# A change to a kernel

A Trainium2 kernel in raw Bass. Each change is traced through the code before it is run; then its result is given, and at the end why.

## The inputs

From the reference program:

~~~python
kernel_name = 'mk_decoder_postln_d1_seqx_r8_f287f1'
~~~

The reference program's inputs, by name, type and shape:

~~~text
x: float32 [32, 64, 128]
ctx_1024: float32 [32, 64, 128]
L0_attn_wq_sem: float32 [128, 64]
L0_attn_wk_sem: float32 [128, 64]
L0_attn_wq_geo: float32 [128, 64]
L0_attn_wk_geo: float32 [128, 64]
L0_attn_wv: float32 [128, 128]
L0_attn_wo: float32 [128, 128]
L0_attn_k_sem_null: float32 [64]
L0_attn_k_geo_null: float32 [64]
L0_attn_v_null: float32 [128]
L0_xattn_Wq: float32 [128, 128]
L0_xattn_bq: float32 [128]
L0_xattn_Wk: float32 [128, 128]
L0_xattn_bk: float32 [128]
L0_xattn_Wv: float32 [128, 128]
L0_xattn_bv: float32 [128]
L0_xattn_Wo: float32 [128, 128]
L0_xattn_bo: float32 [128]
L0_ffn_W1: float32 [8, 128, 512]
L0_ffn_b1: float32 [8, 512]
L0_ffn_W2: float32 [8, 512, 128]
L0_ffn_b2: float32 [8, 128]
L0_ffn_Wr: float32 [128, 8]
L0_ffn_br: float32 [8]
~~~

## The kernel

This version passes the check below. Parts that the changes do not touch are left out, as marked.

~~~python
from contextlib import ExitStack
import numpy as np
import concourse.bass as bass
from concourse import mybir
ALU = mybir.AluOpType
ACT = mybir.ActivationFunctionType
AX = mybir.AxisListType
F32 = mybir.dt.float32
BF16 = mybir.dt.bfloat16
I32 = mybir.dt.int32
U32 = mybir.dt.uint32
P = 128
B, T, D = 32, 64, 128
H, HD = 16, 8
E, F = 8, 512
NT = B * T // P
BPT = P // T
EPS = 1e-5
STRIPS, HPS = 4, 4
FC = F // P
SLOTS = (NT * P + E * (P - 1)) // P
# ... lines 22 to 25 left out
WROW = F + FC
SCALE = 0.5
RING = 6
PAIR = 2 * (HD + 1)
KW = T + 1
EXT = D + E
UCOLS = E + 2 * BPT * 4
# ... lines 33 to 41 left out
NCONST = _at
FIRST_CONSTS, SECOND_CONSTS = COL["center"][0], COL["tap_of"][0]
def routed_at(t):
    return max(t + 2, 5 + t // 2)
class Group:
    def __init__(self, n, first, size):
        self.n, self.first, self.size = n, first, size
# ... lines 49 to 54 stand in the diff
GROUPS = [Group(0, 0, 4), Group(1, 4, 4), Group(2, 8, 2), Group(3, 10, 2), Group(4, 12, 2), Group(5, 14, 2)]
# ... lines 56 to 64 stand in the diff
    def __init__(self, c, i=None, U=1):
        self.c, self.i, self.U = c, i, U
        self.n = c if i is None else i * U + c
    def __add__(self, k):
        return Tile(self.c + k, self.i, self.U)
    def ring(self, size):
        return self.c % size
    def turn(self, size):
        return self.c // size if self.i is None else self.i * (self.U // size) + self.c // size
# ... lines 74 to 80 left out
def decoder_layer(nc, a, out):
    with ExitStack() as ctx:
        def sb(name, shape, dt=F32):
            return ctx.enter_context(nc.sbuf_tensor(name, shape, dt))
        def sem(name):
            return ctx.enter_context(nc.semaphore(name))
        rows_dram = nc.dram_tensor("token_rows", (E * REGION + P, ROW), F32, kind="Internal").ap()
        ps = ctx.enter_context(nc.psum_tensor("ps", [P, 8, 512], F32))
        consts = sb("consts", [P, NCONST])
        cb = sb("cb", [P, 3 * P + KW + 4 * E], BF16)
        ones_f = sb("ones_f", [P, T])
        zero_col, exp_first = sb("zero_col", [P, 1]), sb("exp_first", [P, 1])
        wqk, wv, wo = sb("wqk", [P, 256]), sb("wv", [P, P]), sb("wo", [P, P])
        xattn_w = sb("xattn_w", [P, 4, P])
        cols = sb("cols", [P, 5])
        vnull_bc, woT = sb("vnull_bc", [P, P]), sb("woT", [P, P])
        wr, br_bc = sb("wr", [P, E]), sb("br_bc", [P, E])
        w1, w2 = sb("w1", [P, RING, WROW]), sb("w2", [P, E * FC * D])
        b2_bc = sb("b2_bc", [P, E * D])
        x_all, ctxT = sb("x_all", [P, NT, D]), sb("ctxT", [P, B * T])
        pad_rows = sb("pad_rows", [P, PAD_ROWS, ROW])
        token_ids = sb("token_ids", [P, NT], I32)
        def const(name, parts=P):
            lo, hi = COL[name]
            return consts[0:parts, lo:hi]
# ... lines 106 to 115 left out
        routed = sb("routed", [P, NT, UCOLS])
# ... lines 117 to 126 left out
        x1, y2 = sb("x1", [P, NT, D + UCOLS]), sb("y2", [P, NT, EXT])
        stats, mv = sb("stats", [P, NT, 6]), sb("mv", [P, NT, 2])
        square_sum = sb("square_sum", [P, NT])
        var_eps, rstd, shift = sb("var_eps", [P, 2, NT]), sb("rstd", [P, 2, NT]), sb("shift", [P, NT])
        sumT, skT = sb("sumT", [P, B]), sb("skT", [P, B])
        w_max, w_rec, w_sum = sb("w_max", [P, NT]), sb("w_rec", [P, NT]), sb("w_sum", [P, NT])
        w_tok, w_taps = sb("w_tok", [P, NT, 8]), sb("w_taps", [P, 4, 8, 8])
        w_perm, w_norm = sb("w_perm", [P, NT, 8]), sb("w_norm", [P, NT, 8])
        circ, cw = sb("circ", [P, NT, P]), sb("cw", [P, NT, EXT])
# ... lines 136 to 143 left out
        e_f, e_i = sb("e_f", [P, SLOTS]), sb("e_i", [P, SLOTS], I32)
        gelu_first = sb("gelu_first", [P, 1])
        g_rows = sb("g_rows", [P, RING, ROW])
        z_token = sb("z_token", [P, RING, 1], I32)
        gxT, gelT = sb("gxT", [P, 2, P]), sb("gelT", [P, 2, F])
# ... lines 149 to 155 stand in the diff
            attn_ready attnT_done attnT_ready wo_done wo_used stats_ready
            folds1_done folds1_ready folds2_done folds2_ready wvo_ready ctx_sums sk_done bq_ready sk_ready sk_taps_ready
            x_route_done x_route_ready a_route_done a_route_ready bias_done bias_ready
            cw_done cw_taken cw_ready ranks_in
            routed_done routed_ready agg_ready eps_ready rstd_ready shift_ready x1_ready scaled_ready
            mean_done m_max m_sub m_exp m_sum m_rec taps_ready perm_ready wnorm_ready circ_ready
# ... lines 162 to 175 left out
        class SlotValues:
            def __init__(self, eng, name, table, highest):
                self.eng, self.table, self.highest = eng, table, highest
                self.regs = [eng.alloc_register(f"{name}{r}") for r in range(RING)]
            def load(self, first, n=RING):
                regs = [self.regs[(first.c + k) % RING] for k in range(n)]
                self.eng.reg_load(regs, self.table[0:1, bass.ds(first.n, n)])
            def of(self, t):
                return nc.snap(self.regs[t.ring(RING)], min_val=0, max_val=self.highest)
# ... lines 185 to 187 left out
        w1_in = [S[f"w1_in{r}"] for r in range(RING)]
        strips_ps = ps[:, 0:STRIPS, 0:HPS * KW].rearrange("p s (h k) -> p s h k", k=KW)
        turned_ps = ps[:, 4, :]
        wo_ps, routed_ps = ps[:, 5, 256:384], ps[:, 5, 384:512]
        attn_ps, free6 = ps[:, 6, 0:H * (HD + 1)], ps[:, 6, 144:512]
        qkT_ps, v_ps, attnT_ps = ps[:, 7, 0:256], ps[:, 7, 256:384], ps[:, 7, 384:512]
        counts_ps = ps[:, 2, 0:E]
        def proj_ps(t):
# ... lines 196 to 208 stand in the diff
            def load_x(k):
                lo, hi = X_LOADS[k]
                sp.dma_start(xT[:, lo:hi, :], a["xT"][:, lo * P:hi * P].rearrange("d (t p) -> d t p", p=P)).then_inc(S[f"x_in{k}"], 16)
# ... lines 212 to 229 stand in the diff
            sp.dma_start(br_bc[:, :], a["br"].partition_broadcast(P)).then_inc(S["router_in"], 16)
            sp.dma_start(token_ids[:, :], a["token_ids"]).then_inc(S["ids_in"], 16)
            def fill_region(e):
                region = rows_dram[e * REGION:(e + 1) * REGION, :].rearrange("(p k) w -> p k w", k=PAD_ROWS)
                sp.dma_start(region, pad_rows[:, :, :]).then_inc(S["pads_in"], 16)
            sp.wait_ge(S["pads_made"], 2)
            sp.dma_start(rows_dram[E * REGION:, :], pad_rows[:, 0, :]).then_inc(S["pads_in"], 16)
            for e in range(E):
                fill_region(e)
            sp.dma_start(w2[:, :], a["w2"]).then_inc(S["ffn_in"], 16)
            sp.dma_start(b2_bc[:, :], a["b2"].partition_broadcast(P)).then_inc(S["ffn_in"], 16)
            slot_rows = SlotValues(sp, "row", row_at, E * REGION)
            slot_experts = SlotValues(sp, "w1_of", e_i, E - 1)
            def load_rows(t, static):
                r = t.ring(RING)
                if not static or t.c >= RING:
                    sp.wait_ge(S["token_taken"], t.n - (RING - 1))
                sp.dma_start(g_rows[:, r, :], rows_dram[bass.ds(slot_rows.of(t), P), :]).then_inc(gathered[r], 16)
            def load_w1(t, static):
                r = t.ring(RING)
# ... lines 250 to 266 stand in the diff
                slot_experts.load(Tile(RING, i, RING))
                for c in range(RING, 2 * RING):
                    load_rows(Tile(c, i, RING), False)
                    load_w1(Tile(c, i, RING), False)
# ... lines 271 to 277 left out
        def _(pool):
# ... lines 279 to 283 left out
            def k_blocks(t):
# ... lines 285 to 288 left out
                nc.gpsimd.tensor_tensor(k4[:, r, :, :, 0:T], src, m, ALU.mult).then_inc(S["k4_ready"], 1)
            def null_values(t):
# ... lines 291 to 294 left out
                nc.gpsimd.tensor_tensor(null_v[:, r, :].rearrange("p (h w) -> p h w", w=HD + 1),
                                        null_e[:, r, :].unsqueeze(2).to_broadcast([P, H, HD + 1]),
                                        vnull[:, :].rearrange("p (h w) -> p h w", w=HD + 1), ALU.mult).then_inc(S["null_v_ready"], 1)
# ... lines 298 to 308 stand in the diff
                pool.wait_ge(S["eps2_ready"], g.n + 1)
                nc.gpsimd.tensor_tensor(rstd[:, 1, g.span], var_eps[:, 1, g.span], const("minus_half")[:, g.span], ALU.pow).then_inc(S["rstd2_ready"], 1)
            def context_bias(c):
# ... lines 312 to 333 stand in the diff
                pool.wait_ge(S["x2_ready"], g.first + g.size)
                for t in g.tiles:
                    pool.indirect_dma_start(out=rows_dram, out_offset=bass.IndirectOffsetOnAxis(ap=slots[:, t:t + 1], axis=0),
                                            in_=rows[:, t, :], in_offset=None, bounds_check=E * REGION - 1,
                                            oob_is_err=False).then_inc(S["scattered"], 16)
            nc.gpsimd.memset(pad_rows[:, :, 0:D + 1], 0.0).then_inc(S["pads_made"], 1)
            nc.gpsimd.memset(pad_rows[:, :, D + 1:D + 2].bitcast(I32), NO_TOKEN).then_inc(S["pads_made"], 1)
            rope_add(0)
            rope_add(1)
            pool.wait_ge(S["consts_in"], 16)
# ... lines 344 to 346 left out
            k_blocks(2)
            pool.wait_ge(S["vnull_ready"], 1)
# ... lines 349 to 364 stand in the diff
                    pool.wait_ge(S["wvo_ready"], 1)
                if 2 <= t and CHUNK * (t - 2) < NT:
                    context_bias(t - 2)
                if t == 3:
# ... lines 369 to 380 stand in the diff
                pool.wait_ge(S["z_eps"], turn)
                nc.gpsimd.tensor_tensor(z_rstd[:, r, 1:2], z_rstd[:, r, 0:1], const("minus_half")[:, 0:1], ALU.pow).then_inc(S["z_rs"], 1)
# ... lines 383 to 398 left out
        def _(pe):
            def project(t):
                pe.wait_ge(x_in[t], 16)
                if t >= 3:
                    pe.wait_ge(S["rope_b_done"], t)
                if t >= 7:
                    pe.wait_ge(S["wo_used"], t - 6)
                nc.tensor.matmul(proj_ps(t), xT[:, t, :], wqk[:, :], start=True, stop=True).then_inc(S["proj_done"], 1)
# ... lines 407 to 449 left out
            def mix_values(t):
                r = t % 2
                pe.wait_ge(S["probsT_ready"], t * 2 + 2)
                pe.wait_ge(S["v_ready"], t + 1)
                for c in range(8):
                    for b in range(BPT):
                        at = PAIR * (8 * b + c)
                        last = nc.tensor.matmul(ps[b * T:(b + 1) * T, 6, PAIR * c:PAIR * (c + 1)], probsT[:, r, c, b * T:(b + 1) * T],
                                                v_blocks[:, t % 4, at:at + PAIR], start=True, stop=True)
                last.then_inc(S["attn_done"], 1)
            def turn_attn(t):
                pe.wait_ge(S["attn_ready"], t + 1)
# ... lines 462 to 465 left out
            def project_out(t):
                pe.wait_ge(S["attnT_ready"], t + 1)
                if t >= 1:
                    pe.wait_ge(S["wo_used"], t)
                pe.wait_ge(S["rope_b_done"], min(t + 6, NT))
                nc.tensor.matmul(wo_ps, attnT[:, t, :], wo[:, :], start=True, stop=True).then_inc(S["wo_done"], 1)
# ... lines 472 to 478 stand in the diff
                nc.tensor.matmul(free6[:, 264:264 + E], const("center"), wr[:, :], start=True, stop=True).then_inc(S["folds1_done"], 1)
            def centered_folds():
                center_wr = consts[:, COL["center"][0]:COL["wr_room"][1]]
                pe.wait_ge(S["folds1_ready"], 4)
                nc.tensor.matmul(free6[:, 0:EXT], wvoT[:, :], center_wr, start=True, stop=True)
                nc.tensor.matmul(free6[:, EXT:2 * EXT], bvo_col[:, 0:1].to_broadcast([P, P]), center_wr, start=True, stop=True)
                nc.tensor.matmul(free6[:, 2 * EXT:2 * EXT + E], woT[:, :], const("wr_room"), start=True, stop=True).then_inc(S["folds2_done"], 1)
            def context_keys():
                pe.wait_ge(S["ctx_sums"], 4)
                pe.wait_ge(S["folds2_ready"], 2)
                nc.tensor.matmul(free6[:, 0:B], xattn_w[:, 1, :], sumT[:, :], start=True, stop=True).then_inc(S["sk_done"], 1)
            def route_of_x():
                pe.wait_ge(S["sk_taps_ready"], 1)
                nc.tensor.matmul(free6[:, 0:256], wqc[:, :], sk_taps[:, :, :].rearrange("p b c -> p (b c)"), start=True, stop=True).then_inc(S["x_route_done"], 1)
            def route_of_attn():
                pe.wait_ge(S["x_route_ready"], 1)
                nc.tensor.matmul(free6[:, 0:256], woT[:, :], x_route[:, :, E:], start=True, stop=True).then_inc(S["a_route_done"], 1)
# ... lines 496 to 509 left out
            def route(tiles):
                pe.wait_ge(S["x_route_ready"], 1)
                pe.wait_ge(S["a_route_ready"], 1)
                for k, t in enumerate(tiles):
                    out_t = routed_ps[:, k * UCOLS:(k + 1) * UCOLS]
                    nc.tensor.matmul(out_t, attnT[:, t, :], a_route[:, t, :], start=True, stop=False)
                    last = nc.tensor.matmul(out_t, xT[:, t, :], x_route[:, t, :], start=False, stop=True)
                last.then_inc(S["routed_done"], 1)
            def means(g):
                if alone(g.ready + 1):
                    pe.wait_ge(S["m_sub"], g.n)
                pe.wait_ge(S["bias_ready"], 1)
                out_g = mean_ps(g)
                nc.tensor.matmul(out_g, ident, mean_bias[:, g.span, :].rearrange("p t c -> p (t c)"), start=True, stop=False, skip_group_check=True)
                pe.wait_ge(S["scaled_ready"], g.n + 1)
                for b in range(BPT):
                    rows_b = slice(b * T, (b + 1) * T)
                    last = nc.tensor.matmul(out_g[rows_b, :], ones_f[rows_b, :], x1[rows_b, g.span, EXT + 8 * b:EXT + 8 * b + 8],
# ... lines 528 to 534 stand in the diff
                for j, t in enumerate(range(g.part(k).start, g.part(k).stop)):
# ... lines 536 to 542 stand in the diff
                last = nc.tensor.matmul(out_g, ones_b, region_b[:, 0:E * g.size], start=True, stop=False, skip_group_check=True)
                for t in range(g.first):
                    last = nc.tensor.matmul(out_g, ones_b, onehot[:, t:t + 1, :].to_broadcast([P, g.size, E]),
                                            start=False, stop=True, skip_group_check=True)
                if g is LAST:
# ... lines 548 to 552 left out
                for s in range(1, g.size):
                    last = nc.tensor.matmul(out_g[:, E * s:], ones_b, oh[:, 0:E * (g.size - s)], start=False, stop=True, skip_group_check=True)
                last.then_inc(S["ranks_done"], 1)
                if g is LAST:
# ... lines 557 to 574 stand in the diff
            project(1)
            pe.wait_ge(S["consts_in"], 16)
            pe.wait_ge(S["wv_in"], 16)
            turn_qk(0)
            project(2)
# ... lines 580 to 585 left out
            for t in range(STEPS):
# ... lines 587 to 590 left out
                if t + 1 < NT:
                    scores(t + 1)
# ... lines 593 to 600 stand in the diff
                    centered_folds()
                if t == 2:
                    context_keys()
                if t == 3:
                    route_of_x()
                if t == 4:
                    route_of_attn()
                if t == 5:
# ... lines 609 to 621 stand in the diff
                    turn_probs(t, 0)
                if t + 3 < NT:
# ... lines 624 to 643 stand in the diff
                return ps[:, 6 + r, 0:D]
            def hT_ps(r, c):
                return ps[:, 2 * r + c // 2, (c % 2) * P:(c % 2 + 1) * P]
            def turn_rows(t):
                pe.wait_ge(gathered[t.ring(RING)], (t.turn(RING) + 1) * 16)
                nc.tensor.transpose(gxT_ps(t.ring(2)), g_rows[:, t.ring(RING), 0:D], ident).then_inc(S["gxT_done"], 1)
            def up(t):
                r, q = t.ring(2), t.ring(RING)
                pe.wait_ge(S["gxT_ready"], t.n + 1)
                pe.wait_ge(w1_in[q], (t.turn(RING) + 1) * 16)
# ... lines 654 to 699 left out
        def _(act):
            def copy(o, i):
# ... lines 702 to 710 stand in the diff
                                     ACT.Exp, scale=SCALE).then_inc(S["probsT_ready"], 1)
            def take_attnT(t):
# ... lines 713 to 733 left out
            def first_norm(g):
                act.wait_ge(S["shift_ready"], g.n + 1)
                for t in g.tiles:
                    nc.scalar.activation(x1[:, t, 0:D], y_all[:, t, :], ACT.Identity, scale=rstd[:, 0, t:t + 1],
                                         bias=shift[:, t:t + 1]).then_inc(S["x1_ready"], 1)
            def square_sums(g, k, ready, count):
                act.wait_ge(S[ready], count)
                for t in range(g.part(k).start, g.part(k).stop):
                    nc.scalar.activation(rows[:, t, 0:D], y2[:, t, 0:D], ACT.Square, accum_out=square_sum[:, t:t + 1]).then_inc(S["squared"], 1)
            def second_norm(g):
                act.wait_ge(S["rstd2_ready"], g.n + 1)
                for t in g.tiles:
                    nc.scalar.activation(rows[:, t, 0:D], y2[:, t, 0:D], ACT.Identity, scale=rstd[:, 1, t:t + 1]).then_inc(S["x2_ready"], 1)
            def exp_means(g):
                act.wait_ge(S["m_sub"], g.n + 1)
                nc.scalar.activation(w_tok[:, g.span, :], w_tok[:, g.span, :], ACT.Exp).then_inc(S["m_exp"], 1)
            def exp_logits(g):
                act.wait_ge(S["ld_ready"], g.n + 1)
                nc.scalar.activation(lex[:, g.span, :], lg[:, g.span, :], ACT.Exp).then_inc(S["lex_ready"], 1)
# ... lines 753 to 755 left out
            null_weights(0)
            take_qv(2)
# ... lines 758 to 767 stand in the diff
                    take_probsT(t, 0)
                if t + 3 < NT:
                    take_qv(t + 3)
                if t < NT:
# ... lines 772 to 786 stand in the diff
            def gelu(t):
                r, q = t.ring(2), t.ring(RING)
# ... lines 789 to 806 left out
        def _(dve):
# ... lines 808 to 850 left out
            def residual(t):
                dve.wait_ge(S["wo_done"], t + 1)
                dve.wait_ge(S["proj_done"], min(t + 7, NT))
                v.tensor_tensor(y_all[:, t, :], wo_ps, x_all[:, t, :], ALU.add).then_inc(S["wo_used"], 1)
                dve.wait_ge(S["wo_used"], t + 1)
                v.bn_stats(stats[:, t, :], y_all[:, t, :]).then_inc(S["stats_ready"], 1)
            v.memset(zero_col[:, :], 0.0).then_inc(S["zero_made"], 1)
# ... lines 858 to 863 left out
            dve.wait_ge(S["consts_in"], 16)
            rope(0)
            v.tensor_copy(ident_b, ident)
# ... lines 867 to 883 stand in the diff
                v.tensor_copy(const("wr_room"), free6[:, 264:264 + E]).then_inc(S["folds1_ready"], 1)
            def centered_folds():
                dve.wait_ge(S["folds2_done"], 1)
                dve.wait_ge(S["folds1_ready"], 4)
                v.tensor_copy(wvo[:, :], free6[:, 0:EXT])
                v.tensor_copy(bvo[:, :], free6[:, EXT:2 * EXT]).then_inc(S["wvo_ready"], 1)
                v.tensor_copy(a_route[:, :, 0:E], free6[:, 2 * EXT:2 * EXT + E].unsqueeze(1).to_broadcast([P, NT, E])).then_inc(S["folds2_ready"], 1)
                v.tensor_copy(x_route[:, :, 0:E], const("wr_room").unsqueeze(1).to_broadcast([P, NT, E])).then_inc(S["folds2_ready"], 1)
            def context_sums(c):
                span = slice(c * B // 4, (c + 1) * B // 4)
                dve.wait_ge(S["ctxT_in"], 16)
                v.tensor_reduce(sumT[:, span], ctxT[:, :].rearrange("p (b k) -> p b k", k=T)[:, span, :], AX.X, ALU.add).then_inc(S["ctx_sums"], 1)
            def context_keys():
                v.tensor_scalar(cols[:, 1:3], cols[:, 1:3], float(T), None, ALU.mult).then_inc(S["bq_ready"], 1)
                dve.wait_ge(S["bq_ready"], 1)
                dve.wait_ge(S["sk_done"], 1)
                v.tensor_scalar(skT[:, :], free6[:, 0:B], cols[:, 2:3], 1.0 / (H * T), ALU.add, ALU.mult).then_inc(S["sk_ready"], 1)
# ... lines 901 to 905 left out
                v.tensor_copy(x_route[:, :, E:], free6[:, 0:256].rearrange("p (t c) -> p t c", c=16)).then_inc(S["x_route_ready"], 1)
            def route_of_attn():
                dve.wait_ge(S["a_route_done"], 1)
                v.tensor_copy(a_route[:, :, E:], free6[:, 0:256].rearrange("p (t c) -> p t c", c=16)).then_inc(S["a_route_ready"], 1)
            def query_bias():
                dve.wait_ge(S["bias_done"], 1)
                v.tensor_copy(mean_bias[:, :, :], free6[:, 0:128].rearrange("p (t c) -> p t c", c=8)).then_inc(S["bias_ready"], 1)
            def take_routed(t):
                tiles = routed_in(t)
                v.tensor_copy(routed[:, tiles[0]:tiles[-1] + 1, :], routed_ps[:, 0:UCOLS * len(tiles)].rearrange("p (t c) -> p t c", c=UCOLS)).then_inc(S["routed_ready"], 1)
# ... lines 916 to 924 left out
            def subtract_mean_max(g):
                dve.wait_ge(S["mean_done"], g.n + 1)
                mean = mean_ps(g).rearrange("p (t c) -> p t c", c=8)
                v.tensor_reduce(w_max[:, g.span], mean, AX.X, ALU.max).then_inc(S["m_max"], 1)
                dve.wait_ge(S["m_max"], g.n + 1)
                v.tensor_tensor(w_tok[:, g.span, :], mean, w_max[:, g.span].unsqueeze(2).to_broadcast([P, g.size, 8]),
                                ALU.subtract).then_inc(S["m_sub"], 1)
            def weight_sums(g):
                dve.wait_ge(S["m_exp"], g.n + 1)
                v.tensor_reduce(w_sum[:, g.span], w_tok[:, g.span, :], AX.X, ALU.add).then_inc(S["m_sum"], 1)
                dve.wait_ge(S["m_sum"], g.n + 1)
                v.reciprocal(w_rec[:, g.span], w_sum[:, g.span]).then_inc(S["m_rec"], 1)
            def permute(g):
                dve.wait_ge(S["taps_ready"], g.n + 1)
                v.tensor_reduce(w_perm[:, g.span, :], w_taps[:, 0:g.size, :, :], AX.X, ALU.add).then_inc(S["perm_ready"], 1)
            def second_sum(g, k, done, count, ready):
                dve.wait_ge(S[done], count)
                dve.wait_ge(S["x1_ready"], g.first + g.size)
                dve.wait_ge(S["scaled_ready"], g.n + 1)
                tiles = g.part(k)
                v.tensor_tensor(y2[:, tiles, :], mix_ps(g, k).rearrange("p (t d) -> p t d", d=EXT), x1[:, tiles, 0:EXT],
                                ALU.add).then_inc(S[ready], 1)
            def choose(g):
                shape = [P, g.size, E]
# ... lines 949 to 955 left out
                for t in g.tiles:
                    v.scalar_tensor_tensor(eqr[:, t, :], lg[:, t, :], lmax[:, t:t + 1], const("rev8"), ALU.is_equal, ALU.mult).then_inc(S["eqr_ready"], 1)
                dve.wait_ge(S["eqr_ready"], g.first + g.size)
                v.tensor_reduce(first[:, g.span], eqr_g, AX.X, ALU.max).then_inc(S["first_ready"], 1)
                dve.wait_ge(S["first_ready"], g.n + 1)
                v.tensor_tensor(onehot[:, g.span, :], eqr_g, first[:, g.span].unsqueeze(2).to_broadcast(shape), ALU.is_equal).then_inc(S["onehot_ready"], 1)
                v.tensor_tensor(lg_g, lg_g, top.unsqueeze(2).to_broadcast(shape), ALU.subtract).then_inc(S["ld_ready"], 1)
            def gates(g):
                dve.wait_ge(S["lex_ready"], g.n + 1)
                v.tensor_reduce(lsum[:, g.span], lex[:, g.span, :], AX.X, ALU.add).then_inc(S["lsum_ready"], 1)
                dve.wait_ge(S["lsum_ready"], g.n + 1)
                v.reciprocal(rows[:, g.span, D:D + 1].squeeze(2), lsum[:, g.span]).then_inc(S["gate_ready"], 1)
            def place(g):
                dve.wait_ge(S["ranks_done"], g.n + 1)
# ... lines 970 to 997 stand in the diff
                    v.memset(ones_f[:, :], 1.0)
                    v.memset(ones_b, 1.0)
                    v.tensor_copy(region_b.rearrange("p (t e) -> p t e", e=E), const("region_part").unsqueeze(1).to_broadcast([P, 4, E])).then_inc(S["ranks_in"], 1)
# ... lines 1001 to 1007 stand in the diff
                    weight_folds()
                if t == 1:
# ... lines 1010 to 1013 left out
                    route_of_x()
                if t == 4:
# ... lines 1016 to 1029 stand in the diff
                    dve.wait_ge(S["routed_done"], t - routed_at(0) + 1)
                if 2 <= t < NT + 2:
                    residual(t - 2)
                if routed_in(t):
                    take_routed(t)
                for g in due(t, 0):
# ... lines 1036 to 1047 stand in the diff
            dve.wait_ge(S["counts_done"], 1)
            chained(v.tensor_copy(cnt[:, :], counts_ps))
            chained(v.tensor_tensor(over[:, :, :], cnt[:, :].unsqueeze(2).to_broadcast([P, E, 16]),
                                    const("thresholds").unsqueeze(1).to_broadcast([P, E, 16]), ALU.is_gt))
# ... lines 1052 to 1064 left out
            v.tensor_scalar(e_i[:, :], e_f[:, :], float(E - 1), None, ALU.min).then_inc(S["e_ready"], 1)
# ... lines 1066 to 1171 left out
~~~

## The check

Each version is built for the chip and then run in the instruction-level simulator with its race detector on. The run must end, and the outputs must be finite and agree with the reference within bounds. A version can fail by a data race, a semaphore race, a deadlock, NaN or inf, wrong values, a read of memory that it has not written, or a refusal by the build. The simulator fills memory that was never written with NaN and refuses most reads of bytes that still belong to an earlier tile.

## Change 1, to the kernel above

~~~diff
--- before.py
+++ after.py
@@ -49,6 +49,7 @@
         self.tiles, self.span = range(first, first + size), slice(first, first + size)
         self.ready = routed_at(first + size - 1)
         self.parts = (size + 1) // 2
+        self.more = self.parts - 1
         self.wide_before = 0
     def part(self, k):
         return slice(self.first + 2 * k, min(self.first + 2 * k + 2, self.first + self.size))
@@ -56,9 +57,13 @@
 for _g in GROUPS[1:]:
     _g.wide_before = GROUPS[_g.n - 1].wide_before + (GROUPS[_g.n - 1].parts > 1)
 LAST = GROUPS[-1]
-STEPS = LAST.ready + 7
+STEPS = LAST.ready + LAST.more + 6
 def due(step, lag):
     return [g for g in GROUPS if g.ready + lag == step]
+def due_mixed(step, lag):
+    return [g for g in GROUPS if g.ready + 2 + g.more + lag == step]
+def wide(groups):
+    return [g for g in groups if g.more]
 def routed_in(step):
     return [t for t in range(NT) if routed_at(t) == step]
 class Tile:
@@ -149,7 +154,7 @@
         z, z_stats, z_mv, z_rstd = sb("z", [P, 2, D]), sb("z_stats", [P, 2, 6]), sb("z_mv", [P, 2, 2]), sb("z_rstd", [P, 2, 2])
         z_out = sb("z_out", [P, RING, D])
         S = {name: sem(name) for name in """
-            wqk_in consts_in center_in late_consts_in router_in weights_in wv_in attn_in x_in0 x_in1 x_in2 x_in3 x_in4 x_in5 x_in6
+            wqk_in consts_in center_in late_consts_in router_in weights_in wv_in cols_in vnull_in wo_in x_in0 x_in1 x_in2 x_in3 x_in4 x_in5 x_in6
             x_all_in ctxT_in ffn_in ids_in pads_made pads_in zero_made mask_ready blocks_clear blocks_zero knull_ready vnull_ready
             proj_done rope_b_done rope_done v_done qkT_ready k4_ready
             v_ready null_e_ready scored used0 used1 max_ready probsT_done probsT_ready null_v_ready attn_done attn_w attn_r
@@ -196,13 +201,36 @@
             return ps[:, {1: 6, 2: 4}.get(t, 5), 0:256]
         def alone(step):
             return step >= NT
+        def late(g):
+            return alone(g.ready + 1)
         def mean_ps(g):
             return ps[:, 0, 0:8 * g.size] if alone(g.ready + 1) else free6[:, 272:272 + 8 * g.size]
         def mix_ps(g, k):
             n = EXT * (g.part(k).stop - g.part(k).start)
-            return ps[:, 1, 0:n] if alone(g.ready + 3) else free6[:, 0:n]
+            return ps[:, 1, 0:n] if alone(g.ready + 2) else free6[:, 0:n]
         def ranks_ps(g):
-            return ps[:, 3, 0:E * g.size] if alone(g.ready + 6) else free6[:, 304:304 + E * g.size]
+            return ps[:, 3, 0:E * g.size] if alone(g.ready + 4 + g.more) else free6[:, 304:304 + E * g.size]
+        def scale_routed(eng, ops, g):
+            eng.wait_ge(S["rstd_ready"], g.n + 1)
+            eng.wait_ge(S["routed_ready"], g.ready - routed_at(0) + 1)
+            ops.tensor_tensor(x1[:, g.span, D:], routed[:, g.span, :], rstd[:, 0, g.span].unsqueeze(2).to_broadcast([P, g.size, UCOLS]),
+                              ALU.mult).then_inc(S["scaled_ready"], 1)
+        def taps(eng, ops, g):
+            eng.wait_ge(S["m_exp"], g.n + 1)
+            shape = [P, g.size, 8, 8]
+            ops.tensor_tensor(w_taps[:, 0:g.size, :, :], w_tok[:, g.span, :].unsqueeze(2).to_broadcast(shape),
+                              const("tap_of").rearrange("p (r c) -> p r c", c=8).unsqueeze(1).to_broadcast(shape),
+                              ALU.mult).then_inc(S["taps_ready"], 1)
+        def circulants(eng, ops, g):
+            eng.wait_ge(S["perm_ready"], g.n + 1)
+            eng.wait_ge(S["m_rec"], g.n + 1)
+            ops.tensor_tensor(w_norm[:, g.span, :], w_perm[:, g.span, :],
+                              w_rec[:, g.span].unsqueeze(2).to_broadcast([P, g.size, 8]), ALU.mult).then_inc(S["wnorm_ready"], 1)
+            eng.wait_ge(S["wnorm_ready"], g.n + 1)
+            shape = [P, g.size, 16, 8]
+            ops.tensor_tensor(circ[:, g.span, :].rearrange("p t (a r) -> p t a r", r=8),
+                              const("band").rearrange("p (a r) -> p a r", r=8).unsqueeze(1).to_broadcast(shape),
+                              w_norm[:, g.span, :].unsqueeze(2).to_broadcast(shape), ALU.mult).then_inc(S["circ_ready"], 1)
         block = ctx.enter_context(nc.Block())
         @block.sync
         def _(sp):
@@ -212,18 +240,20 @@
             load_x(0)
             sp.dma_start(wqk[:, :], a["wqk"]).then_inc(S["wqk_in"], 16)
             sp.dma_start(consts[:, 0:FIRST_CONSTS], a["consts"][:, 0:FIRST_CONSTS]).then_inc(S["consts_in"], 16)
+            sp.dma_start(wv[:, :], a["wv"]).then_inc(S["wv_in"], 16)
             load_x(1)
-            sp.dma_start(wv[:, :], a["wv"]).then_inc(S["wv_in"], 16)
+            sp.dma_start(cols[:, :], a["cols"]).then_inc(S["cols_in"], 16)
             load_x(2)
-            sp.dma_start(cols[:, :], a["cols"]).then_inc(S["attn_in"], 16)
-            sp.dma_start(vnull_bc[:, :], a["v_null"].partition_broadcast(P)).then_inc(S["attn_in"], 16)
+            sp.dma_start(vnull_bc[:, :], a["v_null"].partition_broadcast(P)).then_inc(S["vnull_in"], 16)
             load_x(3)
-            sp.dma_start(wo[:, :], a["wo"]).then_inc(S["attn_in"], 16)
+            sp.dma_start(wo[:, :], a["wo"]).then_inc(S["wo_in"], 16)
             sp.dma_start(xattn_w[:, :, :], a["xattn_w"]).then_inc(S["weights_in"], 16)
+            sp.dma_start(consts[:, FIRST_CONSTS:SECOND_CONSTS], a["consts"][:, FIRST_CONSTS:SECOND_CONSTS]).then_inc(S["center_in"], 16)
             sp.dma_start(wr[:, :], a["wr"]).then_inc(S["weights_in"], 16)
-            sp.dma_start(consts[:, FIRST_CONSTS:SECOND_CONSTS], a["consts"][:, FIRST_CONSTS:SECOND_CONSTS]).then_inc(S["center_in"], 16)
+            sp.dma_start(woT[:, :], a["woT"]).then_inc(S["weights_in"], 16)
             load_x(4)
-            sp.dma_start(woT[:, :], a["woT"]).then_inc(S["weights_in"], 16)
+            sp.dma_start(ctxT[:, :], a["ctxT"]).then_inc(S["ctxT_in"], 16)
+            sp.dma_start(x_all[:, :, :], a["x"].rearrange("(t p) d -> p t d", p=P)).then_inc(S["x_all_in"], 16)
             sp.dma_start(consts[:, SECOND_CONSTS:], a["consts"][:, SECOND_CONSTS:]).then_inc(S["late_consts_in"], 16)
             load_x(5)
             load_x(6)
@@ -250,17 +280,11 @@
                 if not static or t.c >= RING:
                     sp.wait_ge(S["gel_ready"], (t.n - (RING - 1)) * 2)
                 sp.dma_start(w1[:, r, :], a["w1"][bass.ds(slot_experts.of(t) * P, P), :]).then_inc(w1_in[r], 16)
-            sp.wait_ge(S["e_ready"], 1)
-            slot_experts.load(Tile(0))
-            for n in range(3):
-                load_w1(Tile(n), True)
             sp.wait_ge(S["row_at_ready"], 1)
             slot_rows.load(Tile(0))
             sp.wait_ge(S["scattered"], 16 * NT)
             for n in range(RING):
                 load_rows(Tile(n), True)
-            for n in range(3, RING):
-                load_w1(Tile(n), True)
             n0 = (SLOTS - RING) // RING
             with sp.Fori(0, n0) as i:
                 slot_rows.load(Tile(RING, i, RING))
@@ -298,11 +322,6 @@
             def inverse_std(g):
                 pool.wait_ge(S["eps_ready"], g.n + 1)
                 nc.gpsimd.tensor_tensor(rstd[:, 0, g.span], var_eps[:, 0, g.span], const("minus_half")[:, g.span], ALU.pow).then_inc(S["rstd_ready"], 1)
-            def scale_routed(g):
-                pool.wait_ge(S["rstd_ready"], g.n + 1)
-                pool.wait_ge(S["routed_ready"], g.ready - routed_at(0) + 1)
-                nc.gpsimd.tensor_tensor(x1[:, g.span, D:], routed[:, g.span, :], rstd[:, 0, g.span].unsqueeze(2).to_broadcast([P, g.size, UCOLS]),
-                                        ALU.mult).then_inc(S["scaled_ready"], 1)
             def second_inverse_std(g):
                 pool.wait_ge(S["squared"], g.first + g.size)
                 nc.gpsimd.tensor_scalar(var_eps[:, 1, g.span], square_sum[:, g.span], 1.0 / D, EPS, ALU.mult, ALU.add).then_inc(S["eps2_ready"], 1)
@@ -312,22 +331,6 @@
                 pool.wait_ge(S["cw_taken"], c + 1)
                 cw_c = cw[:, CHUNK * c:min(CHUNK * c + CHUNK, NT), :]
                 nc.gpsimd.tensor_tensor(cw_c, cw_c, bvo[:, :].unsqueeze(1).to_broadcast(list(cw_c.shape)), ALU.add).then_inc(S["cw_ready"], 1)
-            def taps(g):
-                pool.wait_ge(S["m_exp"], g.n + 1)
-                shape = [P, g.size, 8, 8]
-                nc.gpsimd.tensor_tensor(w_taps[:, 0:g.size, :, :], w_tok[:, g.span, :].unsqueeze(2).to_broadcast(shape),
-                                        const("tap_of").rearrange("p (r c) -> p r c", c=8).unsqueeze(1).to_broadcast(shape),
-                                        ALU.mult).then_inc(S["taps_ready"], 1)
-            def circulants(g):
-                pool.wait_ge(S["perm_ready"], g.n + 1)
-                pool.wait_ge(S["m_rec"], g.n + 1)
-                nc.gpsimd.tensor_tensor(w_norm[:, g.span, :], w_perm[:, g.span, :],
-                                        w_rec[:, g.span].unsqueeze(2).to_broadcast([P, g.size, 8]), ALU.mult).then_inc(S["wnorm_ready"], 1)
-                pool.wait_ge(S["wnorm_ready"], g.n + 1)
-                shape = [P, g.size, 16, 8]
-                nc.gpsimd.tensor_tensor(circ[:, g.span, :].rearrange("p t (a r) -> p t a r", r=8),
-                                        const("band").rearrange("p (a r) -> p a r", r=8).unsqueeze(1).to_broadcast(shape),
-                                        w_norm[:, g.span, :].unsqueeze(2).to_broadcast(shape), ALU.mult).then_inc(S["circ_ready"], 1)
             def scatter(g):
                 pool.wait_ge(S["slots_ready"], g.n + 1)
                 pool.wait_ge(S["gate_ready"], g.n + 1)
@@ -349,16 +352,22 @@
             for t in range(STEPS):
                 for g in due(t, 1):
                     inverse_std(g)
-                for g in due(t, 5):
+                for g in due_mixed(t, 1):
                     second_inverse_std(g)
                 if t + 3 < NT:
                     rope_add(t + 3)
                 for g in due(t, 1):
-                    scale_routed(g)
+                    if not late(g):
+                        scale_routed(pool, nc.gpsimd, g)
                 if t < NT:
                     null_values(t)
                 for g in due(t, 2):
-                    taps(g)
+                    if not late(g):
+                        circulants(pool, nc.gpsimd, g)
+                if t == GROUPS[0].ready + GROUPS[0].more + 5:
+                    pool.wait_ge(S["pads_in"], 16 * (E + 1))
+                for g in due_mixed(t, 3):
+                    scatter(g)
                 if t + 3 < NT:
                     k_blocks(t + 3)
                 if t == 2:
@@ -369,12 +378,9 @@
                     pool.wait_ge(S["late_consts_in"], 16)
                     pool.wait_ge(S["ids_in"], 16)
                     nc.gpsimd.tensor_copy(rows[:, :, D + 1:D + 2].bitcast(I32).squeeze(2), token_ids[:, :])
-                for g in due(t, 2):
-                    circulants(g)
-                if t == GROUPS[0].ready + 6:
-                    pool.wait_ge(S["pads_in"], 16 * (E + 1))
-                for g in due(t, 6):
-                    scatter(g)
+                for g in due(t, 1):
+                    if not late(g):
+                        taps(pool, nc.gpsimd, g)
             def deviation(t):
                 r = t.ring(2)
                 turn = count_first(pool, t.n + 1)
@@ -472,7 +478,7 @@
             def weight_folds():
                 pe.wait_ge(S["weights_in"], 48)
                 pe.wait_ge(S["center_in"], 16)
-                pe.wait_ge(S["attn_in"], 48)
+                pe.wait_ge(S["cols_in"], 16)
                 nc.tensor.matmul(free6[:, 0:128], xattn_w[:, 3, :], xattn_w[:, 2, :], start=True, stop=True)
                 nc.tensor.matmul(free6[:, 128:256], xattn_w[:, 0, :], const("center"), start=True, stop=True)
                 nc.tensor.matmul(free6[:, 256:257], xattn_w[:, 3, :], cols[:, 3:4], start=True, stop=True)
@@ -528,7 +534,7 @@
                                             start=False, stop=True, skip_group_check=True)
                 last.then_inc(S["mean_done"], 1)
             def mix_context(g, k, done):
-                if alone(g.ready + 3):
+                if alone(g.ready + 2):
                     pe.wait_ge(S["y2_a_ready"], g.n)
                 pe.wait_ge(S["cw_ready"], -(-(g.first + g.size) // CHUNK))
                 pe.wait_ge(S["circ_ready"], g.n + 1)
@@ -536,7 +542,7 @@
                     last = nc.tensor.matmul(mix_ps(g, k)[:, j * EXT:(j + 1) * EXT], circ[:, t, :], cw[:, t, :], start=True, stop=True)
                 last.then_inc(S[done], 1)
             def ranks(g):
-                if alone(g.ready + 6):
+                if alone(g.ready + 4 + g.more):
                     pe.wait_ge(S["ranks_taken"], g.n)
                 pe.wait_ge(S["ranks_in"], 1)
                 out_g = ranks_ps(g)
@@ -557,18 +563,16 @@
                     for t in g.tiles:
                         last = nc.tensor.matmul(counts_ps, ones_b, onehot[:, t, :], start=False, stop=(t == NT - 1))
                     last.then_inc(S["counts_done"], 1)
-            def second_turn_read(t):
+            def sixth_bank_read(t):
+                if 1 <= t < NT + 1:
+                    pe.wait_ge(S["attn_ready"], t)
                 for g in due(t, 1):
                     pe.wait_ge(S["m_sub"], g.n + 1)
-                for g in due(t, 3):
+                for g in due(t, 2):
                     pe.wait_ge(S["y2_a_ready"], g.n + 1)
-            def first_turn_read(t):
-                if 1 <= t < NT + 1:
-                    pe.wait_ge(S["attn_ready"], t)
-                for g in due(t, 4):
-                    if g.parts > 1:
-                        pe.wait_ge(S["y2_b_ready"], g.wide_before + 1)
-                for g in due(t, 6):
+                for g in wide(due(t, 3)):
+                    pe.wait_ge(S["y2_b_ready"], g.wide_before + 1)
+                for g in due_mixed(t, 2):
                     pe.wait_ge(S["ranks_taken"], g.n + 1)
             pe.wait_ge(S["wqk_in"], 16)
             project(0)
@@ -593,8 +597,9 @@
                 if t == 0:
                     pe.wait_ge(S["rope_b_done"], 3)
                 if t <= NT:
-                    second_turn_read(t - 1)
-                    first_turn_read(t - 1)
+                    sixth_bank_read(t - 1)
+                if 1 <= t < NT + 1:
+                    mix_values(t - 1)
                 if t == 0:
                     weight_folds()
                 if t == 1:
@@ -609,13 +614,24 @@
                     query_bias()
                 if t == 6:
                     pe.wait_ge(S["bias_ready"], 1)
-                for g in due(t, 6):
+                for g in due_mixed(t, 2):
                     ranks(g)
-                for g in due(t, 4):
-                    if g.parts > 1:
-                        mix_context(g, 1, "mix_b_done")
-                if 1 <= t < NT + 1:
-                    mix_values(t - 1)
+                for g in wide(due(t, 3)):
+                    mix_context(g, 1, "mix_b_done")
+                for g in due(t, 2):
+                    mix_context(g, 0, "mix_a_done")
+                for g in due(t, 1):
+                    means(g)
+                if t == 2:
+                    pe.wait_ge(S["wo_in"], 16)
+                if routed_in(t - 1):
+                    pe.wait_ge(S["routed_ready"], t - routed_at(0))
+                if 2 <= t < NT + 2:
+                    project_out(t - 2)
+                if routed_in(t):
+                    route(routed_in(t))
+                if t + 4 < NT:
+                    project(t + 4)
                 if t < NT:
                     if 2 <= t and CHUNK * (t - 2) < NT:
                         pe.wait_ge(S["cw_taken"], t - 1)
@@ -624,20 +640,6 @@
                     turn_qk(t + 3)
                 if t < NT:
                     turn_probs(t, 1)
-                if routed_in(t - 1):
-                    pe.wait_ge(S["routed_ready"], t - routed_at(0))
-                if 2 <= t < NT + 2:
-                    project_out(t - 2)
-                if routed_in(t):
-                    route(routed_in(t))
-                if t + 4 < NT:
-                    project(t + 4)
-                if not alone(t) and (due(t, 1) or due(t, 3)):
-                    first_turn_read(t)
-                for g in due(t, 1):
-                    means(g)
-                for g in due(t, 3):
-                    mix_context(g, 0, "mix_a_done")
             def gxT_ps(r):
                 return ps[:, 4 + r, 0:P]
             def y_ps(r):
@@ -702,9 +704,6 @@
                 return nc.scalar.activation(o, i, ACT.Copy)
             act.wait_ge(S["zero_made"], 1)
             nc.scalar.activation(exp_first[:, :], zero_col[:, :], ACT.Exp)
-            act.wait_ge(S["consts_in"], 16)
-            act.dma_start(ctxT[:, :], a["ctxT"]).then_inc(S["ctxT_in"], 16)
-            act.dma_start(x_all[:, :, :], a["x"].rearrange("(t p) d -> p t d", p=P)).then_inc(S["x_all_in"], 16)
             def take_probsT(t, half):
                 act.wait_ge(S["probsT_done"], t * 2 + 1 + half)
                 nc.scalar.activation(probsT[:, t % 2, 4 * half:4 * half + 4, :].rearrange("p a b -> p (a b)"), turned_ps,
@@ -758,10 +757,14 @@
             for t in range(STEPS):
                 if 2 <= t < NT + 2:
                     take_attnT(t - 2)
+                for g in due_mixed(t, 2):
+                    exp_logits(g)
+                    if g is LAST:
+                        nc.scalar.activation(gelu_first[:, :], zero_col[:, :], ACT.Gelu)
                 for g in due(t, 2):
-                    exp_means(g)
-                for g in due(t, 6):
-                    exp_logits(g)
+                    first_norm(g)
+                for g in due_mixed(t, 1):
+                    second_norm(g)
                 if 2 <= t and CHUNK * (t - 2) < NT:
                     take_context(t - 2)
                 if t < NT:
@@ -772,15 +775,19 @@
                     take_probsT(t, 1)
                 if t + 1 < NT:
                     null_weights(t + 1)
+                for g in due(t, 1):
+                    exp_means(g)
                 for g in due(t, 2):
-                    first_norm(g)
-                for g in due(t, 5):
-                    second_norm(g)
-                for g in due(t, 4):
                     square_sums(g, 0, "y2_a_ready", g.n + 1)
-                    if g.parts > 1:
-                        square_sums(g, 1, "y2_b_ready", g.wide_before + 1)
-            nc.scalar.activation(gelu_first[:, :], const("minus_half")[:, 0:1], ACT.Gelu)
+                for g in wide(due(t, 3)):
+                    square_sums(g, 1, "y2_b_ready", g.wide_before + 1)
+            act.wait_ge(S["e_ready"], 1)
+            slot_experts = SlotValues(act, "first_w1_of", e_i, E - 1)
+            slot_experts.load(Tile(0))
+            def load_w1(t):
+                act.dma_start(w1[:, t.c, :], a["w1"][bass.ds(slot_experts.of(t) * P, P), :]).then_inc(w1_in[t.c], 16)
+            for n in range(RING):
+                load_w1(Tile(n))
             def take_rows(t):
                 act.wait_ge(S["gxT_done"], t.n + 1)
                 copy(gxT[:, t.ring(2), :], ps[:, 4 + t.ring(2), 0:P]).then_inc(S["gxT_ready"], 1)
@@ -867,17 +874,18 @@
             v.memset(causal_b[:, T:KW], 0.0)
             v.tensor_copy(causal_b[:, 0:T], const("causal")).then_inc(S["mask_ready"], 1)
             rope(1)
-            dve.wait_ge(S["attn_in"], 48)
+            dve.wait_ge(S["cols_in"], 16)
             v.tensor_scalar(k4[:, :, :, :, T].rearrange("p r b h -> p (r b) h"), const("strip_head").unsqueeze(1).to_broadcast([P, 2 * BPT, HPS]),
                             cols[:, 0:1], None, ALU.mult).then_inc(S["knull_ready"], 1)
             rope(2)
             vnull_h = vnull[:, :].rearrange("p (h w) -> p h w", w=HD + 1)
             v.memset(vnull_h[:, :, HD], 1.0)
+            dve.wait_ge(S["vnull_in"], 16)
             v.tensor_copy(vnull_h[:, :, 0:HD], vnull_bc[:, :].rearrange("p (h w) -> p h w", w=HD)).then_inc(S["vnull_ready"], 1)
             subtract_max(0)
             def weight_folds():
                 dve.wait_ge(S["folds1_done"], 1)
-                dve.wait_ge(S["attn_in"], 48)
+                dve.wait_ge(S["cols_in"], 16)
                 v.tensor_copy(wvoT[:, :], free6[:, 0:128]).then_inc(S["folds1_ready"], 1)
                 v.tensor_copy(wqc[:, :], free6[:, 128:256]).then_inc(S["folds1_ready"], 1)
                 v.tensor_tensor(bvo_col[:, :], free6[:, 256:257], cols[:, 4:5], ALU.add).then_inc(S["folds1_ready"], 1)
@@ -970,28 +978,27 @@
                 v.tensor_tensor(slot_f[:, g.span, :], ranks_ps(g).rearrange("p (t e) -> p t e", e=E), onehot[:, g.span, :], ALU.mult).then_inc(S["ranks_taken"], 1)
                 dve.wait_ge(S["ranks_taken"], g.n + 1)
                 v.tensor_reduce(slots[:, g.span], slot_f[:, g.span, :], AX.X, ALU.max).then_inc(S["slots_ready"], 1)
-            def first_turn_written(t):
-                for g in due(t, 6):
-                    dve.wait_ge(S["ranks_done"], g.n + 1)
-                for g in due(t, 4):
-                    if g.parts > 1:
-                        dve.wait_ge(S["mix_b_done"], g.wide_before + 1)
+            def sixth_bank_written(t):
                 if 1 <= t < NT + 1:
                     dve.wait_ge(S["attn_done"], t)
-            def second_turn_written(t):
+                for g in due_mixed(t, 2):
+                    dve.wait_ge(S["ranks_done"], g.n + 1)
+                for g in wide(due(t, 3)):
+                    dve.wait_ge(S["mix_b_done"], g.wide_before + 1)
+                for g in due(t, 2):
+                    dve.wait_ge(S["mix_a_done"], g.n + 1)
                 for g in due(t, 1):
                     dve.wait_ge(S["mean_done"], g.n + 1)
-                for g in due(t, 3):
-                    dve.wait_ge(S["mix_a_done"], g.n + 1)
             for t in range(STEPS):
+                for g in due(t, 2):
+                    if not late(g):
+                        weight_sums(g)
+                        permute(g)
+                for g in due(t, 1):
+                    if late(g):
+                        scale_routed(dve, v, g)
                 if t + 3 < NT:
                     rope(t + 3)
-                if not alone(t - 1):
-                    second_turn_written(t - 1)
-                for g in due(t, 2):
-                    subtract_mean_max(g)
-                for g in due(t, 4):
-                    second_sum(g, 0, "mix_a_done", g.n + 1, "y2_a_ready")
                 if t == 2:
                     dve.wait_ge(S["late_consts_in"], 16)
                     v.tensor_copy(tri_b, const("earlier"))
@@ -1001,7 +1008,7 @@
                 if t + 1 < NT:
                     subtract_max(t + 1)
                 if not alone(t):
-                    first_turn_written(t)
+                    sixth_bank_written(t)
                 if 1 <= t < NT + 1:
                     normalize(t - 1)
                 if t == 0:
@@ -1016,14 +1023,14 @@
                     route_of_attn()
                 if t == 5:
                     query_bias()
-                for g in due(t, 6):
+                for g in due(t, 1):
+                    subtract_mean_max(g)
+                for g in due(t, 2):
+                    second_sum(g, 0, "mix_a_done", g.n + 1, "y2_a_ready")
+                for g in wide(due(t, 3)):
+                    second_sum(g, 1, "mix_b_done", g.wide_before + 1, "y2_b_ready")
+                for g in due_mixed(t, 2):
                     place(g)
-                for g in due(t, 4):
-                    if g.parts > 1:
-                        second_sum(g, 1, "mix_b_done", g.wide_before + 1, "y2_b_ready")
-                for g in due(t, 2):
-                    weight_sums(g)
-                    permute(g)
                 if t == 2:
                     dve.wait_ge(S["x_all_in"], 16)
                 if routed_in(t):
@@ -1036,12 +1043,18 @@
                     variance(g)
                 for g in due(t, 1):
                     shifts(g)
-                for g in due(t, 6):
+                for g in due_mixed(t, 2):
                     gates(g)
                 if t == 5:
                     dve.wait_ge(S["router_in"], 16)
-                for g in due(t, 5):
+                for g in due_mixed(t, 1):
                     choose(g)
+                for g in due(t, 1):
+                    if late(g):
+                        weight_sums(g)
+                        taps(dve, v, g)
+                        permute(g)
+                        circulants(dve, v, g)
                 if t < 2:
                     context_sums(2 * t)
                     context_sums(2 * t + 1)
~~~

### Trace

1. Hunks in order.
   - Group gains `more`. `STEPS` becomes `LAST.ready + LAST.more + 6`, and `due_mixed` and `wide` are new.
   - Semaphore `attn_in` splits into `cols_in`, `vnull_in` and `wo_in`.
   - `mix_ps` and `ranks_ps` change their `alone` thresholds. `scale_routed`, `taps` and `circulants` move out with an engine argument.
   - SP: loads are reordered, and `ctxT` and `x_all` come from ACT's queue. The first six w1 loads and the `e_ready` wait leave SP.
   - Pool: late groups are dropped, and taps, circulants and scatter move.
   - PE: `weight_folds` waits on `cols_in`. The two bank 6 turns merge into `sixth_bank_read`. `mix_values` moves to the head of the step, and means, mix and ranks follow it.
   - ACT: exp, norm, square and `gelu_first` are reordered, and six w1 loads are added.
   - DVE: `cols_in` and `vnull_in` waits, `sixth_bank_written`, reordered stages, and late groups' work on DVE.

2. Schedule. `ready` is 6, 9, 11, 13, 15, 17 and `more` is 1, 1, 0, 0, 0, 0. `STEPS` is 23, so steps are 0 to 22. Lag 1 falls at 7, 10, 12, 14, 16, 18, lag 2 at 8, 11, 13, 15, 17, 19, and wide lag 3 at 9 and 12. `due_mixed` lag 1 gives 10, 13, 14, 16, 18, 20, lag 2 gives 11, 14, 15, 17, 19, 21, and lag 3 gives 12, 15, 16, 18, 20, 22. The last scatter is at 22, inside the loop. The pads wait `t == GROUPS[0].ready + GROUPS[0].more + 5` is 12, the first scatter's step, and stands before it.

3. Split of `attn_in`. Is any reader left without its load? `cols` is read by PE in `weight_folds` after `cols_in` 16, and by DVE for `k4` after the same wait. `vnull_bc` is read after `dve.wait_ge(S["vnull_in"], 16)`. `wo` is first read by `project_out(0)` at t=2, after `pe.wait_ge(S["wo_in"], 16)`. `woT` still counts in `weights_in` 48. Each printed read has its wait.

4. w1 loads. ACT waits `e_ready` 1, loads its own registers and issues six loads to `w1_in[0..5]`. SP's loop load to slot r waits `gel_ready >= (t.n - 5) * 2`. That follows `up` having waited for the first 16 on that slot, so the two increments of one semaphore are separated. SP now reads `e_i` in `slot_experts.load(Tile(RING, i, RING))` after `row_at_ready` only. The line that increments `row_at_ready` is left out, so its order against `e_ready` cannot be settled here.

5. Late groups. Groups 4 and 5 have `ready + 1` of 16 and 18. Scale runs on DVE at 16 and 18, and its `rstd_ready` comes from Pool's `inverse_std` in the same step. That needs `eps_ready` from an earlier step's `variance`, as the printed order suggests. DVE's chain `weight_sums`, `taps`, `permute`, `circulants` at 16 waits `m_exp` 5, which ACT gives at its lag 1 after `m_sub`, and `m_sub` is earlier in the same DVE step. No cycle appears.

6. Bank 6 in later steps. `attn_ps` is bank 6 columns 0:144 and `free6` is columns 144:512 of the same bank. PE at step 8: `sixth_bank_read(7)` waits `attn_ready` 7 and `m_sub` 1, then `mix_values(7)` and `mix_context(G0, 0)` write. DVE at step 8 waits `attn_done` 8 and `mix_a_done` 1 before `normalize(7)`. So DVE reads only once every group matmul PE writes there in that step is done. At 15 DVE also waits `ranks_done` 3 and `mix_a_done` 4. At 16 PE writes only `mix_values(15)` to bank 6, since group 4's means use bank 0. These steps are sound.

7. Bank 6 in steps 1 to 5. PE also writes `free6` in `centered_folds` (t=1), `context_keys` (2), `route_of_x` (3), `route_of_attn` (4) and `query_bias` (5). Before the change these calls stood ahead of `mix_values(t - 1)`, so `attn_done` t covered them. Now `mix_values(t - 1)` comes first and they come after it. Does `sixth_bank_written` cover them? Its lines wait on `attn_done`, `ranks_done`, `mix_b_done`, `mix_a_done` and `mean_done`. None is for `folds2_done`, `sk_done` or `x_route_done`.

8. Run t=1 by hand.
   - PE: `sixth_bank_read(0)` waits nothing, as `1 <= 0` is false and no group is due. `mix_values(0)` writes `ps[..., 6, 0:144]` and its last matmul raises `attn_done` to 1. Next is `centered_folds`: `pe.wait_ge(S["folds1_ready"], 4)`, then `nc.tensor.matmul(free6[:, 0:EXT], ...)` and two more, in bank 6 on all quadrants.
   - `folds1_ready` reaches 4 in DVE's `weight_folds` at t=0, before DVE's step 1, so that wait says nothing about `normalize(0)`.
   - DVE at t=1: `dve.wait_ge(S["attn_done"], 1)` passes, and `normalize(0)` takes the attention result from bank 6. Its body is left out, but `sixth_bank_read` waits on `attn_ready` as the sign that this read is over. Only afterwards does DVE's `centered_folds` wait `folds2_done` 1.

9. Could another wait order them? DVE ahead of `normalize(0)` in step 1 has `rope(4)`, whose `project(4)` is in PE step 0, and `subtract_max(2)`, whose `scores(2)` is issued before `mix_values(0)`. Neither follows `centered_folds`. On PE's side, `attn_ready` 1 is awaited only in `sixth_bank_read(1)`, at step 2. So DVE's reads and PE's three matmuls start from the same event with nothing between them.

10. Step 2 repeats it: `context_keys` waits `ctx_sums` 4 and `folds2_ready` 2, both from DVE step 1, while `normalize(1)` is in DVE step 2. In step 3 `sk_taps_ready` likewise comes from work that precedes `normalize(2)`.

11. Does disjointness of columns excuse it? The Trainium skill's PSUM page says a TensorE write and a VectorE access on the same bank and 32-partition quadrant collide even on disjoint columns, without arbitration, and asks for a semaphore guard by bank. The kernel guards that way elsewhere: `residual` waits `proj_done` `min(t + 7, NT)` before reading bank 5, although `proj_ps` and `wo_ps` use different columns.

12. Weighing. The end-of-loop moves and semaphore split close on printed lines, and the `e_i` read rests on an unseen line. The bank 6 overlap at t=1 is unordered on every schedule and is met early, before any output exists. The forecast is a PSUM bank conflict between PE's `centered_folds` matmuls and DVE's `normalize(0)`, reported as a data race.

Verdict before the run: it fails with a data race (chance of passing: 6 in 100).

### Result

The version failed with a data race.

~~~text
PsumBankConflict: PSUM bank conflict (core 0): PE WRITE(ps) and the earlier DVE READ(ps) both use PSUM bank 6, partitions 0-31, and nothing orders them: the earlier instruction is DVE instruction #34 and engine PE is only synchronized with DVE instructions through #30.
Prior Instruction I-3315 : DVE TensorCopy out=[dt.float32@consts_set+336:[[830, 128], [1, 8]]] in=[dt.float32@ps_set+3480:[[4096, 128], [1, 8]]]  update:S[folds1_ready]++1
Current Instruction I-890 :  PE Matmult wait:S[v_ready]>=1 out=[dt.float32@ps_set+3072:[[4096, 64], [1, 18]]] in=[dt.float32@v_blocks_set:[[1152, 128], [1, 18]], dt.float32@probsT_set:[[2048, 128], [1, 64]]] start_tensor_calc=True stop_tensor_calc=True tile_size=(128, 64) tile_position=(0, 0) 
~~~

## Trying a fix

The prior instruction is DVE's copy to `const("wr_room")` in `weight_folds`: it reads `ps` from 3480, which is bank 6 (3072) plus 144 plus 264. The current one is PE's first matmul of `mix_values(0)`, 18 columns from 3072. The change put `mix_values(t - 1)` ahead of the fold calls, so `folds1_ready` 4, awaited inside `centered_folds`, no longer precedes it. Steps 7 to 10 blame the same move but name the opposite overlap, `centered_folds` against `normalize(0)`. Steps 2 to 6 repeat the slip, the last through `bias_ready`. With the folds left in bank 6, a repair must have DVE's earlier reads of that bank done before `mix_values`, and the fold matmuls before `attn_done`. Moving the call behind the `t == 6` wait does both; adding waits alone would need lines on two engines.

~~~diff
--- before.py
+++ after.py
@@ -599,6 +599,4 @@
                 if t <= NT:
                     sixth_bank_read(t - 1)
-                if 1 <= t < NT + 1:
-                    mix_values(t - 1)
                 if t == 0:
                     weight_folds()
@@ -615,4 +613,6 @@
                 if t == 6:
                     pe.wait_ge(S["bias_ready"], 1)
+                if 1 <= t < NT + 1:
+                    mix_values(t - 1)
                 for g in due_mixed(t, 2):
                     ranks(g)
~~~

Each fold call again waits for DVE's previous read before `mix_values` writes, and `attn_done` then follows the fold matmuls, so `normalize` waits for them too. From step 7 the PE order is unchanged, still ahead of ranks, mixes and means. No new wait or cycle is added. The main risk is a later fault hidden by the early stop, chiefly SP's read of `e_i` after `row_at_ready` alone, whose increment is left out; its order is likely sound. Chance of passing: 80 in 100.

The patched version failed with a data race.

~~~text
RaceCondition: Single-core race (core 0)
READ(e_i) without proper synchronization with prior op WRITE(e_i) which is DVE instruction #404, but this READ is only synchronized with DVE instructions through #402.
Prior Instruction I-4056 : DVE TensorScalarPtr wait:S[ef_ready]>=1 out=[dt.int32@e_i_set:[[23, 128], [1, 23]]] in=[dt.float32@e_f_set:[[23, 128], [1, 23]], 7] op0=AluOpType.min reverse0=False op1=AluOpType.bypass reverse1=False apply_transpose=False is_tensor_scalar_addr=False is_scalar_tensor_tensor=False is_tensor_tensor_scan=False negate_second_output=False  update:S[e_ready]++1
Current Instruction I-147 :  SP TensorLoad out=[R[SP_w1_of0], R[SP_w1_of1], R[SP_w1_of2], R[SP_w1_of3], R[SP_w1_of4], R[SP_w1_of5]] in=[dt.int32@e_i_set:R[SP_tmp_145][[23, 1], [1, 6]], dt.int32@e_i_set:R[SP_tpb_base_hi][[23, 1], [1, 6]]] 
~~~

### A second try, on top of the first

The bank conflict is gone, and a fault that it hid now shows. SP's TensorLoad reads six values of `e_i` into `w1_of0` to `w1_of5`, while DVE #404, the `ALU.min` write that raises `e_ready`, is past the #402 that SP has followed. The reader is `slot_experts.load(Tile(RING, i, RING))` in SP's loop. The change removed `sp.wait_ge(S["e_ready"], 1)` along with SP's first w1 loads, but SP still reads the table later. ACT's new wait orders ACT's own load, not this read of SP's. Step 4 left this open: `row_at_ready` is likely raised no later than #402, so it does not cover the write. SP needs its own `e_ready` wait before the loop. Placing it after the first `load_rows` calls keeps those independent of it and leaves the moved loads on ACT.

~~~diff
--- before.py
+++ after.py
@@ -286,4 +286,5 @@
             for n in range(RING):
                 load_rows(Tile(n), True)
+            sp.wait_ge(S["e_ready"], 1)
             n0 = (SLOTS - RING) // RING
             with sp.Fori(0, n0) as i:
~~~

The wait stands before every printed SP read of `e_i`, and `e_ready` is raised by the write itself, so the race closes. DVE raises it once, and both SP and ACT only wait for at least 1, so no count changes. The write depends on the counts, not on the loads that SP issues in its loop, so a cycle is unlikely. What remains is a third fault in the later FFN slots, where the w1 loads now come from two queues. Chance of passing: 86 in 100.

The patched version passed the check.

The run confirms both edits together; the first alone failed, the second was not run alone, and the patched version was not run on a chip. It cures both faults. `mix_values` gives up its lead over the fold calls in steps 1 to 5.

In try 1, "must" is too strong for the second half: DVE waits for the folds before `normalize` would also do. So would PE waits for `attn_ready` before the fold calls, taking that semaphore as the sign that `normalize` has read; "would need lines on two engines" is therefore false. For steps 3 and 5 the try also rests on left-out lines: the one that raises `sk_taps_ready`, and PE's `query_bias`. In try 2, "now come from two queues" is false of later slots: ACT issues only the first six.

## Why change 1 failed

The Trainium skill's PSUM page gives the first rule: a TensorE write and a VectorE read of one bank and 32-partition quadrant must be ordered, even on disjoint columns. The wait in `centered_folds` had protected `mix_values(0)` by standing before it.

The second rule is that each engine that reads a table needs its own ordering after the write. SP's removed `e_ready` wait had covered its loop too.

The skill measures such bank overlaps as `PSUM_COLLISION` with wrong read data, so on a chip, where the two overlap in time, that error would be expected and the `wr_room` copy could be wrong (not run).

The trace in hindsight. Class and hoist were right, the first pair was not. Step 7 decided it: the setup folds now follow `mix_values(t - 1)`.

Step 12 is false in "between PE's `centered_folds` matmuls and DVE's `normalize(0)`": the message names another pair, and its read lies one step earlier. Step 8 noted that `sixth_bank_read(0)` "waits nothing" but asked only about the later DVE reads.

The trace's own pair is a likely second conflict, not run alone; the body of `normalize` is left out. The patched version orders it through `attn_done`, which again follows the folds. Step 9 is false in "is awaited only in `sixth_bank_read(1)`": `turn_attn(0)` waits for `attn_ready` 1 as well, though the line that calls it is left out.

The `e_i` doubt of step 4 was real: the second run reported that read as a race, so `row_at_ready` did not cover it. Step 4 is false in "after `row_at_ready` only", as is "alone" in try 1: SP also waits for `scattered` before its loop, and by the message that wait did not cover the read either. Try 1, which called its order "likely sound", was wrong there.

To carry over. When a matmul block moves ahead of another user of the same PSUM bank, list the waits it used to inherit from that neighbour, and check both directions: earlier reads before its write, and later writes before its reader. When work moves to another engine with its wait, check what else on the first engine that wait had covered.
